# A change to a kernel

A Trainium2 kernel in raw Bass. Each change is traced through the code before it is run; then its result is given, and at the end why.

## The inputs

From the reference program:

~~~python
kernel_name = 'mk_gnn_resnorm_d2_gnn_r8_3cdf98'
~~~

The reference program's inputs, by name, type and shape:

~~~text
x: float32 [12500, 256]
src: int32 [200000]
dst: int32 [200000]
edge_type_64: int32 [200000]
L0_gnn_query_emb: float32 [256]
L0_gnn_Wq: float32 [256, 256]
L0_gnn_bq: float32 [256]
L0_gnn_Wk: float32 [256, 256]
L0_gnn_bk: float32 [256]
L0_gnn_Wv: float32 [256, 256]
L0_gnn_bv: float32 [256]
L0_gnn_rel_w: float32 [64, 64]
L0_gnn_Wo: float32 [256, 256]
L0_gnn_bo: float32 [256]
L0_gnn_gamma: float32 [256]
L0_gnn_beta: float32 [256]
L1_gnn_W1: float32 [256, 256]
L1_gnn_b1: float32 [256]
L1_gnn_W2: float32 [256, 256]
L1_gnn_b2: float32 [256]
L1_gnn_wa1: float32 [256]
L1_gnn_ba1: float32 [1]
L1_gnn_wa2: float32 [256]
L1_gnn_ba2: float32 [1]
~~~

## The kernel

This version passes the check below. Parts that the changes do not touch are left out, as marked.

~~~python
import concourse.bass as bass
from concourse import mybir
from contextlib import ExitStack
fp32 = mybir.dt.float32
bf16 = mybir.dt.bfloat16
i32 = mybir.dt.int32
ALU = mybir.AluOpType
ACT = mybir.ActivationFunctionType
AX = mybir.AxisListType
P = 128
N = 12500
E = 200000
D = 256
H = 4
DH = D // H
R = 64
NB = -(-N // P)
LAST_ROWS = N - (NB - 1) * P
T = -(-E // P)
U = 4
# ... lines 21 to 27 stand in the diff
DEEP = 8
ACT_STEPS = 2
G = -(-(T + NB - 1) // TURN) * V
QUARTER = G // 4
S = G * U
BANKS = -(-S // 512)
C = S // P
AW = D + H
XW = D + 4
LOGN = 18
FREE = 11
F = (1 << LOGN) // P
NODE_BITS = 14
NODE_MASK = (1 << NODE_BITS) - 1
KEY_BIAS = 1 << 30
PAD_NODE = NB * P - 1
EPS = 1e-5
LOWEST = -1.0e30
assert S % P == 0 and C * P >= T and PAD_NODE >= N and PAD_NODE < (1 << NODE_BITS) and NB <= P
# ... lines 47 to 58 left out
    def __init__(self, eng, sem, per_loop=0):
        self.eng, self.sem, self.per_loop, self.n, self.turn = eng, sem, per_loop, 0, 0
# ... lines 61 to 85 left out
def skewed(eng, stages, step=None):
    deepest = max(lag for lag, _ in stages)
    first = -(-(deepest + 4) // 4) * 4
    last = first + (NB - 1 - first) // 4 * 4
    def turn(i, w):
        for lag, stage in stages:
            if not isinstance(i, int) or 0 <= i - lag < NB:
# ... lines 93 to 102 left out
    for i in range(last, NB + deepest):
        turn(i, i % 4)
def rows_of(b):
    return LAST_ROWS if isinstance(b, int) and b == NB - 1 else P
def blocks_of(nc, eng, places, g):
    at = (g % QUARTER) * U
    return nc.values_load_multi_w_load_instructions(
        places[g // QUARTER * 32:g // QUARTER * 32 + 1, at:at + U], engines=[eng.engine], min_val=0, max_val=NB - 1,
        skip_runtime_bounds_check_because="the merged order of tiles and blocks ends at the last block")[1]
def gnn_kernel(nc, x, src, dst, edge_type, query, wq, bq, wk, bk, wv, bv, rel_w, wo, bo, gamma, beta,
               w1, b1, w2, b2, wa1, ba1, wa2, ba2, out):
    with ExitStack() as ctx:
        def sb(name, shape, dt=fp32):
            return ctx.enter_context(nc.sbuf_tensor(name, shape, dt))
        def dram(name, shape, dt=fp32):
            return nc.dram_tensor(name, shape, dt, kind="Internal").ap()
        t = {"spent": []}
        t["kv_rows"] = dram("kv_rows", (N, 2 * D))
        t["v_edges"] = dram("v_edges", (S * P, D))
# ... lines 122 to 127 stand in the diff
        t["ident_h"] = sb("ident_h", [P, P], bf16)
# ... lines 129 to 140 stand in the diff
            project(nc, t, query, wq, bq, wk, bk, wv, bv)
            build_steps(nc, t, 0)
            edge_scores(nc, t, rel_w)
            softmax_numerators(nc, t)
            aggregate(nc, t)
# ... lines 146 to 153 stand in the diff
    x, tab, ident, ones = t["x"], t["node_tab"], t["ident"], t["ones"]
    with ExitStack() as ctx:
        def sb(name, shape, dt=fp32):
            return ctx.enter_context(nc.sbuf_tensor(name, shape, dt))
        def sem(name):
            t["spent"].append(ctx.enter_context(nc.semaphore(name)))
            return t["spent"][-1]
        x_in = [sb(f"x_in{u}", [P, D]) for u in range(2)]
        enh = [sb(f"enh{u}", [P, 2, P]) for u in range(2)]
        kv_out = [sb(f"kv_out{u}", [P, 2 * D]) for u in range(2)]
        w_qkv = sb("w_qkv", [P, 2, 3 * D])
        b_qkv, b_rest = sb("b_qkv", [3 * D // P, P]), sb("b_rest", [3 * D // P, P])
        b_part = [sb(f"b_part{k}", [3 * D // P, P], bf16) for k in range(3)]
        b_parts = sb("b_parts", [3, 3 * D], bf16)
# ... lines 168 to 171 left out
        pbit = sb("pbit", [P, 8], i32)
        pid = sb("pid", [P, 1], i32)
        ps_xt = ctx.enter_context(nc.psum_tensor("ps_xt", [P, 2, P], fp32))
        ps_q = ctx.enter_context(nc.psum_tensor("ps_q", [P, D], fp32))
        ps_kv = [ctx.enter_context(nc.psum_tensor(f"ps_kv{u}", [P, 2 * D], fp32)) for u in range(2)]
# ... lines 177 to 185 left out
        block = ctx.enter_context(nc.Block())
        @block.sync
        def _(sp):
            sp.wait_ge(pads_set, 1)
            for n, a in enumerate((t["src"], t["dst"])):
# ... lines 191 to 193 left out
            for n, (w, b) in enumerate(((wq, bq), (wk, bk), (wv, bv))):
# ... lines 195 to 198 left out
            def load(b, u):
                r = rows_of(b)
                sp.dma_start(x_in[u][0:r, :], x[bass.ds(b * P, r), :]).then_inc(x_loaded[u], 16)
# ... lines 202 to 213 left out
        def _(pool):
# ... lines 215 to 233 left out
            def body(b, u):
                r = rows_of(b)
                pool.wait_ge(evacuated, b + 1)
                pool.dma_start(t["kv_rows"][bass.ds(b * P, r), :], kv_out[u][0:r, :]).then_inc(kv_stored[u], 16)
            block_pairs(pool, body)
            for u in range(2):
                pool.wait_ge(kv_stored[u], NB // 2 * 16)
        @block.scalar
        def _(act):
# ... lines 243 to 250 left out
            def evacuate(b, u):
# ... lines 252 to 256 left out
                nc.scalar.activation(kv_out[u][:, :], ps_kv[u][:, :], ACT.Copy).then_inc(evacuated, 1)
# ... lines 258 to 268 left out
            def transpose(b, u):
                pe.wait_ge(x_loaded[u], (b - u) * 8 + 16)
                for c in range(2):
                    last = nc.tensor.transpose(ps_xt[:, c, :], x_in[u][:, c * P:(c + 1) * P], ident[:, :])
                last.then_inc(xt_ready, 1)
# ... lines 274 to 321 left out
def build_steps(nc, t, layer):
    with ExitStack() as ctx:
        def sb(name, shape, dt=fp32):
            return ctx.enter_context(nc.sbuf_tensor(f"{name}_{layer}", shape, dt))
        def sem(name):
            t["spent"].append(ctx.enter_context(nc.semaphore(f"{name}_{layer}")))
            return t["spent"][-1]
        names = (("dst", "src", "edge_type"), ("key",))[layer]
        other, places = t[f"other{layer}"], t[f"places{layer}"]
        local = t["local1"] if layer else sb("local_made", [P, S])
# ... lines 332 to 335 left out
        partition = sb("partition", [P, 2])
# ... lines 337 to 339 left out
        before = sb("before", [P, C, 2, P], bf16)
# ... lines 341 to 350 left out
        nodes_set, what_turned, what_copied, stored = sem("nodes_set"), sem("what_turned"), sem("what_copied"), sem("steps_stored")
# ... lines 352 to 357 left out
        block = ctx.enter_context(nc.Block())
        @block.sync
        def _(sp):
# ... lines 361 to 374 left out
            sp.dma_start(t["local0_in"], local[:, :]).then_inc(stored, 16)
            for n in range(2):
                sp.wait_ge(what_copied, n + 1)
                sp.dma_start(t["what_rows"][n, :, :].rearrange("(c p) e -> p c e", p=P), turned_what[:, n, :, :]).then_inc(stored, 16)
            sp.wait_ge(stored, 3 * 16)
        @block.gpsimd
        def _(pool):
            step = Serial(pool, pool_step)
            if layer == 0:
                for n, pad in zip(names, (PAD_NODE, 0, 0)):
                    step(nc.gpsimd.memset(raw[n][:, full_c:C, :], pad))
                pool.sem_inc(pads_set, 1)
            step(nc.gpsimd.iota(iota_p[:, :], [[1, P]], base=P, channel_multiplier=0,
                                allow_small_or_imprecise_dtypes=True))
            step(nc.gpsimd.iota(partition[:, :], [[P, 2]], base=0, channel_multiplier=1,
                                allow_small_or_imprecise_dtypes=True))
            step(nc.gpsimd.memset(tile_end[:, 0, 0:1], -1.0))
            pool.sem_inc(ids_set, 1)
        @block.scalar
        def _(act):
            if layer == 0:
                act.wait_ge(edges_in, loads * 16)
                for a in arrays[1:]:
                    nc.scalar.copy(a[:, :, :].bitcast(fp32), a[:, :, :]).then_inc(far_ready, 1)
            for n, (v, chunks) in enumerate(fills):
                if v > 0:
                    into = what[:, 1, :] if v == 2 else other
                    act.wait_ge(val_ready, n + 1)
                    nc.scalar.copy(into[:, chunks[0] * P:(chunks[-1] + 1) * P].rearrange("p (c s) -> p c s", s=P),
                                   ps_val[n % BANKS][:, 0:len(chunks), :]).then_inc(val_left[n % BANKS], 1)
            for k in range(BANKS):
                act.wait_ge(val_left[k], len(range(k, len(fills), BANKS)))
            if layer == 0:
                for n in range(2):
                    act.wait_ge(what_turned, n + 1)
                    nc.scalar.copy(turned_what[:, n, :, :], ps_what[:, n, 0:C, :]).then_inc(what_copied, 1)
        @block.vector
        def _(dve):
# ... lines 413 to 415 left out
            if layer:
# ... lines 417 to 419 left out
            step(dve.tensor_scalar(tile_end[:, :, 1], last_block[:, :], partition[:, 0:1], None, ALU.add))
            step(dve.tensor_scalar(tile_end[:, 1:C, 0], tile_end[:, 0:C - 1, 1], -float(P), None, ALU.add))
            dve.tensor_tensor(before.rearrange("q c k s -> q (c k) s"), t["iota"][:, :].unsqueeze(1).broadcast_to([P, 2 * C, P]),
                              tile_end[:, :, :].rearrange("q c k -> q (c k)").unsqueeze(2).broadcast_to([P, 2 * C, P]), ALU.is_gt)\
                .then_inc(before_ready, 1)
            step(dve.tensor_copy(node[:, :, :].bitcast(fp32), node[:, :, :]))
            if layer:
                step(dve.tensor_scalar(raw["key"][:, :, :], raw["key"][:, :, :], NODE_MASK, None, ALU.bitwise_and))
                step(dve.tensor_copy(raw["key"][:, :, :].bitcast(fp32), raw["key"][:, :, :]))
            dve.wait_ge(tile_ready, 1)
            for k in range(2):
                step(dve.tensor_scalar(hit[:, :, k, :], ps_tile[:, 0:C, :], partition[:, k:k + 1], None, ALU.is_equal))
            dve.sem_inc(hit_ready, 1)
            step(dve.tensor_tensor(block_row[:, :, :], iota_p[:, :].unsqueeze(1).broadcast_to([P, C, P]), ps_tile[:, 0:C, :],
# ... lines 434 to 439 stand in the diff
            for n, (v, chunks) in enumerate(fills):
                if v == 0:
                    dve.wait_ge(val_ready, n + 1)
                    dve.scalar_tensor_tensor(local[:, chunks[0] * P:(chunks[-1] + 1) * P].rearrange("p (c s) -> p c s", s=P),
                                             block_row[:, chunks[0]:chunks[-1] + 1, :], -float(P),
                                             ps_val[n % BANKS][:, 0:len(chunks), :], ALU.mult, ALU.add).then_inc(val_left[n % BANKS], 1)
            for k in range(BANKS):
                dve.wait_ge(val_left[k], len(range(k, len(fills), BANKS)))
            if layer == 0:
                step(dve.tensor_scalar(what[:, 0, :], local[:, :], -1.0, float(P), ALU.max, ALU.min))
                dve.sem_inc(nodes_set, 1)
        @block.tensor
        def _(pe):
            pe.wait_ge(before_ready, 1)
            for j in range(BANKS):
                chunks = range(j * 4, min(C, j * 4 + 4))
# ... lines 456 to 460 left out
            if layer == 0:
                pe.wait_ge(far_ready, 2)
            for n, (v, chunks) in enumerate(fills):
# ... lines 464 to 471 left out
            if layer == 0:
                pe.wait_ge(tile_left, 1)
                pe.wait_ge(nodes_set, 1)
                for n in range(2):
                    for c in range(C):
                        last = nc.tensor.transpose(ps_what[:, n, c, :], what[:, n, c * P:(c + 1) * P], t["ident_h"][:, :])
                    last.then_inc(what_turned, 1)
def edge_scores(nc, t, rel_w):
    with ExitStack() as ctx:
        def sb(name, shape, dt=fp32):
            return ctx.enter_context(nc.sbuf_tensor(name, shape, dt))
        def pb(name, shape, dt=fp32):
            return ctx.enter_context(nc.psum_tensor(name, shape, dt))
        def sem(name):
            t["spent"].append(ctx.enter_context(nc.semaphore(name)))
            return t["spent"][-1]
        rel_in = sb("rel_in", [R, DH])
        rel_02 = sb("rel_02", [R, DH])
        rows = [sb(f"s_rows{u}", [P, U, 2 * D]) for u in range(KV_RING)]
        minus_p = sb("minus_p", [P, 1])
        apart = [sb(f"apart{u}", [P, 2, U, P], bf16) for u in range(SPREAD)]
        hot = [sb(f"hot{u}", [P, 2, U, P]) for u in range(2)]
# ... lines 494 to 496 left out
        rows_in, rows_used = [nc.alloc_semaphore(name=f"s_rows_in{u}") for u in range(KV_RING)], sem("s_rows_used")
        minus_ready, apart_ready, hot_ready = (sem(f"s_{n}") for n in ("minus_ready", "apart_ready", "hot_ready"))
        v_stored, spread_in = [sem(f"s_v_stored{u}") for u in range(KV_RING)], [sem(f"s_spread_in{u}") for u in range(SPREAD)]
        picked, picked_used, scored = sem("s_picked"), sem("s_picked_used"), sem("s_scored")
        keys, two_signs, ident = t["keys"], t["two_signs"], t["ident"]
# ... lines 502 to 505 left out
        block = ctx.enter_context(nc.Block())
        @block.sync
        def _(sp):
            sp.dma_start(rel_in[:, :], rel_w).then_inc(weights_in, 16)
            def spread(g):
                if g >= SPREAD:
                    sp.wait_ge(hot_ready, g - SPREAD + 1)
# ... lines 513 to 517 left out
            for g in range(G):
# ... lines 519 to 526 left out
                sp.wait_ge(rows_in[g % KV_RING], 16 * U * (g // KV_RING + 1))
                sp.dma_start(t["v_edges"][g * U * P:(g + 1) * U * P, :].rearrange("(k p) d -> p k d", p=P),
                             rows[g % KV_RING][:, :, D:2 * D]).then_inc(v_stored[g % KV_RING], 16)
            for u in range(KV_RING):
                sp.wait_ge(v_stored[u], 16 * len(range(u, G, KV_RING)))
            sp.wait_ge(local_in, 16)
        @block.gpsimd
        def _(pool):
            nc.gpsimd.iota(minus_p[:, :], [[1, 1]], base=0, channel_multiplier=-1,
                           allow_small_or_imprecise_dtypes=True).then_inc(minus_ready, 1)
            for g in range(G):
                if g >= KV_RING:
                    pool.wait_ge(scored, g - KV_RING + 1)
                    pool.wait_ge(v_stored[g % KV_RING], 16 * (g // KV_RING))
                for k in range(U):
                    pool.indirect_dma_start(out=rows[g % KV_RING][:, k, :], out_offset=None, in_=t["kv_rows"],
                                            in_offset=bass.IndirectOffsetOnAxis(ap=t["other0"][:, g * U + k:g * U + k + 1], axis=0))\
                        .then_inc(rows_in[g % KV_RING], 16)
        @block.scalar
        def _(act):
            act.wait_ge(weights_in, 16)
            nc.scalar.mul(rel_02[:, :], rel_in[:, :], 0.2).then_inc(rel_ready, 1)
            act.wait_ge(minus_ready, 1)
            for g in range(G):
                act.wait_ge(spread_in[g % SPREAD], 16 * (g // SPREAD + 1))
                nc.scalar.activation(apart[g % SPREAD][:, :, :, :], apart[g % SPREAD][:, :, :, :], ACT.Abs,
                                     bias=minus_p[:, 0:1]).then_inc(apart_ready, 1)
                act.wait_ge(apart_ready, g + 1)
                if g >= 2:
                    act.wait_ge(picked, g - 1)
                nc.scalar.activation(hot[g % 2][:, :, :, :], apart[g % SPREAD][:, :, :, :], ACT.Relu,
                                     scale=-1.0, bias=t["ones"][:, 0:1]).then_inc(hot_ready, 1)
                for f, (at, _) in enumerate(MERGES):
                    q = g - at - 4
                    if 0 <= q < 4:
                        act.wait_ge(flipped, 4 * f + q + 1)
                        nc.scalar.copy(pair[0][:, q * 512:(q + 1) * 512], ps_flip[:, q % 2, :]).then_inc(flip_copied, 1)
        @block.vector
        def _(dve):
            def halves(now, distance, first, end):
                return (z[:, first:end].rearrange("p (n two d) -> p n two d", two=2, d=distance) for z in (pair[now], pair[1 - now]))
            def merge():
                flips, done, now = 0, 0, MERGES[0][1]
                for k in range(FREE + 1, LOGN + 1):
                    for q in range(4):
# ... lines 572 to 574 left out
                        dve.tensor_scalar(v, v, two_signs[:, k - FREE - 1:k - FREE], None, ALU.mult).then_inc(to_flip, 1)
# ... lines 576 to 619 left out
            for g in range(G):
# ... lines 621 to 623 left out
                dve.wait_ge(rows_in[g % KV_RING], 16 * U * (g // KV_RING + 1))
# ... lines 625 to 627 left out
                dve.tensor_tensor(key, key, ps_q[g % 2][:, :, :], ALU.mult).then_inc(picked_used, 1)
                dve.wait_ge(picked_used, g + 1)
                dve.tensor_reduce(t["score"][:, g * U * H:(g + 1) * U * H].rearrange("p (k h) -> p k h", h=H), by_head, AX.X, ALU.add)\
# ... lines 631 to 633 left out
            dve.wait_ge(scored, G)
        @block.tensor
        def _(pe):
            pe.wait_ge(rel_ready, 1)
            for g in range(G):
                blocks = blocks_of(nc, pe, t["places0"], g)
                pe.wait_ge(hot_ready, g + 1)
# ... lines 641 to 658 left out
def softmax_numerators(nc, t):
    with ExitStack() as ctx:
        def sb(name, shape, dt=fp32):
            return ctx.enter_context(nc.sbuf_tensor(name, shape, dt))
        def sem(name):
            return ctx.enter_context(nc.semaphore(name))
        W = S * H
        tab = t["node_tab"]
        y, fwd, bwd = tab[:, 0:W], tab[:, W:2 * W], tab[:, 2 * W:3 * W]
        loc, valid, pen = (tab[:, 3 * W + k * S:3 * W + (k + 1) * S] for k in range(3))
        score = t["score"]
# ... lines 670 to 678 left out
        rows = [score[0:H, k * S:(k + 1) * S] for k in range(4)]
# ... lines 680 to 690 left out
        block = ctx.enter_context(nc.Block())
        @block.tensor
        def _(pe):
            ident = t["ident"]
# ... lines 695 to 725 left out
        def _(pool):
            pool.wait_ge(less_max, 1)
            nc.gpsimd.memset(tab[:, 2 * W:], 0.0)
        @block.scalar
        def _(act):
            act.wait_ge(loc_turned, 1)
            nc.scalar.copy(loc, ps_rows[:, 0:S]).then_inc(loc_copied, 1)
            for c in range(C):
                act.wait_ge(y_turned, c + 1)
                nc.scalar.copy(by_head(y)[:, c, :, :], ps_y[c % 2][:, :, :]).then_inc(y_copied, 1)
            act.wait_ge(differs_ready, 1)
            nc.scalar.activation(by_head(restart[:, 0:W])[:, :, :, 1:P], differs[:, :, 1:P].unsqueeze(2).broadcast_to([P, C, H, P - 1]),
                                 ACT.Copy, scale=LOWEST).then_inc(restart_ready, 1)
            for k in range(4):
                act.wait_ge(ends_turned, k + 1)
                nc.scalar.copy(rows[k], ps_rows[0:H, 0:S]).then_inc(ends_copied, 1)
            for c in range(C):
                act.wait_ge(w_turned, c + 1)
                nc.scalar.activation(score[:, c * P * H:(c + 1) * P * H].rearrange("p (s h) -> p h s", h=H), ps_y[c % 2][:, :, :],
                                     ACT.Exp).then_inc(w_copied, 1)
            act.wait_ge(w_copied, C)
# ... lines 747 to 803 left out
def aggregate(nc, t):
    with ExitStack() as ctx:
        def sb(name, shape, dt=fp32):
            return ctx.enter_context(nc.sbuf_tensor(name, shape, dt))
        def sem(name):
            return ctx.enter_context(nc.semaphore(name))
        tab = t["node_tab"]
        hot = [sb(f"a_hot{u}", [P, U, P]) for u in range(4)]
        terms = [sb(f"a_terms{u}", [P, U, AW]) for u in range(DEEP)]
        ps_sum = [ctx.enter_context(nc.psum_tensor(f"ps_sum{u}", [P, U, 512], fp32)) for u in range(2)]
        rows_in, act_weighed, pool_weighed = [sem(f"a_rows_in{u}") for u in range(DEEP)], sem("a_act_weighed"), sem("a_pool_weighed")
        hot_ready, summed, added = sem("a_hot_ready"), sem("a_summed"), sem("a_added")
        cleared = sem("a_cleared")
        block = ctx.enter_context(nc.Block())
        @block.sync
        def _(sp):
            for g in range(G):
                if g >= DEEP:
                    sp.wait_ge(summed, g - DEEP + 1)
                sp.dma_start(terms[g % DEEP][:, :, 0:D],
                             t["v_edges"][g * U * P:(g + 1) * U * P, :].rearrange("(k p) d -> p k d", p=P)).then_inc(rows_in[g % DEEP], 16)
        @block.gpsimd
        def _(pool):
            for spent in t["spent"]:
                pool.sem_clear(spent)
            for g in range(G):
                pool.wait_ge(rows_in[g % DEEP], 16 * (g // DEEP + 1))
                weight = t["score"][:, (g * U + ACT_STEPS) * H:(g + 1) * U * H].rearrange("p (k h) -> p k h", h=H)
                by_head = terms[g % DEEP][:, ACT_STEPS:U, 0:D].rearrange("p k (h d) -> p k h d", h=H)
                nc.gpsimd.tensor_tensor(by_head, by_head, weight.unsqueeze(3).broadcast_to([P, U - ACT_STEPS, H, DH]), ALU.mult)\
                    .then_inc(pool_weighed, 1)
        @block.scalar
        def _(act):
            for g in range(G):
                if g >= DEEP:
                    act.wait_ge(summed, g - DEEP + 1)
                nc.scalar.copy(terms[g % DEEP][:, :, D:AW],
                               t["score"][:, g * U * H:(g + 1) * U * H].rearrange("p (k h) -> p k h", h=H))
                act.wait_ge(rows_in[g % DEEP], 16 * (g // DEEP + 1))
                for k in range(ACT_STEPS):
                    for h in range(H):
                        head = terms[g % DEEP][:, k, h * DH:(h + 1) * DH]
                        at = (g * U + k) * H + h
                        last = nc.scalar.activation(head, head, ACT.Copy, scale=t["score"][:, at:at + 1])
                last.then_inc(act_weighed, 1)
        @block.vector
        def _(dve):
            def encode(g):
                if g >= 4:
                    dve.wait_ge(summed, g - 3)
                local = t["local0"][:, g * U:(g + 1) * U].unsqueeze(2).broadcast_to([P, U, P])
                dve.tensor_tensor(hot[g % 4][:, :, :], t["iota"][:, :].unsqueeze(1).broadcast_to([P, U, P]), local, ALU.is_equal)\
                    .then_inc(hot_ready, 1)
            def add(g):
                blocks = blocks_of(nc, dve, t["places0"], g)
                dve.wait_ge(summed, g + 1)
                for k in range(U):
                    acc = tab[:, bass.ds(blocks[k] * AW, AW)]
                    if g * U + k:
                        dve.wait_ge(added, g * U + k)
                    dve.tensor_tensor(acc, acc, ps_sum[g % 2][:, k, 0:AW], ALU.add).then_inc(added, 1)
            dve.memset(tab[:, 0:S * H], 0.0).then_inc(cleared, 1)
            dve.wait_ge(cleared, 1)
            for g in range(G):
                encode(g)
                if g >= LAG:
                    add(g - LAG)
            for g in range(G - LAG, G):
                add(g)
            dve.wait_ge(added, G * U)
        @block.tensor
        def _(pe):
            for g in range(G):
                pe.wait_ge(hot_ready, g + 1)
                pe.wait_ge(act_weighed, g + 1)
                pe.wait_ge(pool_weighed, g + 1)
                if g >= 2:
                    pe.wait_ge(added, (g - 1) * U)
                for k in range(U):
                    last = nc.tensor.matmul(ps_sum[g % 2][:, k, 0:AW], hot[g % 4][:, k, :], terms[g % DEEP][:, k, :],
                                            start=True, stop=True)
                last.then_inc(summed, 1)
def update_nodes(nc, t, wo, bo, gamma, beta, w1, b1, w2, b2, wa1, ba1, wa2, ba2):
    with ExitStack() as ctx:
        def sb(name, shape, dt=fp32):
            return ctx.enter_context(nc.sbuf_tensor(name, shape, dt))
        def ring(name, shape, n=4):
            return [sb(f"{name}{u}", shape) for u in range(n)]
        def pb(name, shape):
            return [ctx.enter_context(nc.psum_tensor(f"{name}{u}", shape, fp32)) for u in range(2)]
        def sem(name):
            return ctx.enter_context(nc.semaphore(name))
        tab, ident, ones_h = t["node_tab"], t["ident"], t["ones_h"]
        slots = tab[:, 0:NB * AW].rearrange("p (b w) -> p b w", w=AW)
        w_o, w_12 = sb("w_o", [P, 2, D]), sb("w_12", [P, 2, 2 * D])
        wide = {n: sb(f"wide_{n}", [P, D]) for n in ("gamma", "beta", "wa1", "wa2")}
# ... lines 900 to 915 left out
        z_over, x1_ready, a1_ready, xj_ready = (sem(f"n_{n}") for n in ("z_over", "x1_ready", "a1_ready", "xj_ready"))
# ... lines 917 to 920 left out
        block = ctx.enter_context(nc.Block())
# ... lines 922 to 924 left out
        def _(sp):
            for k, b in enumerate((bo, b1, b2)):
                sp.dma_start(b_row[2 * k:2 * k + 2, :], b.rearrange("(a n) -> a n", n=P)).then_inc(weights_in, 16)
            sp.dma_start(w_o[:, :, :], wo.rearrange("(c p) n -> p c n", p=P)).then_inc(weights_in, 16)
# ... lines 929 to 940 left out
            for n, a in (("gamma", gamma), ("beta", beta), ("wa1", wa1), ("wa2", wa2)):
                sp.dma_start(wide[n][:, :], a.partition_broadcast(P)).then_inc(weights_in, 16)
            for k, (w, a) in enumerate(((w1, ba1), (w2, ba2))):
                sp.dma_start(w_12[:, :, k * D:(k + 1) * D], w.rearrange("(c p) n -> p c n", p=P)).then_inc(weights_in, 16)
                sp.dma_start(ba[:, k:k + 1], a.partition_broadcast(P)).then_inc(weights_in, 16)
# ... lines 946 to 954 left out
            for u in range(4):
                sp.wait_ge(xj_stored[u], 16 * len(range(u, NB, 4)))
        @block.gpsimd
        def _(pool):
# ... lines 959 to 966 left out
            for b in range(NB):
# ... lines 968 to 970 left out
                nc.gpsimd.tensor_tensor(z[b % 4], y[b % 4], wide["gamma"][:, :], ALU.mult).then_inc(z_scaled, 1)
                pool.wait_ge(z_scaled, b + 1)
                nc.gpsimd.tensor_tensor(z[b % 4], z[b % 4], wide["beta"][:, :], ALU.add).then_inc(z_moved, 1)
                pool.wait_ge(z_moved, b + 1)
                nc.gpsimd.tensor_tensor(z[b % 4], z[b % 4], x_in[b % X_RING][:, :], ALU.add).then_inc(z_ready, 1)
        @block.scalar
        def _(act):
            act.wait_ge(pads_set, 5)
            def fifth(b):
# ... lines 980 to 983 left out
                nc.scalar.activation(hx[b % 4][:, 0:2 * D], ps_h[b % 2][:, :], ACT.Copy, scale=0.2).then_inc(fifth_ready, 1)
            def copy_x1_t(b):
# ... lines 986 to 988 left out
                nc.scalar.copy(x1_t[b % 4][:, :, :], ps_x1[b % 2][:, :, :]).then_inc(x1_t_ready, 1)
            def root_z(b):
                act.wait_ge(z_var, b + 1)
                nc.scalar.activation(small[b % 8][:, 18:19], small[b % 8][:, 15:16], ACT.Sqrt, bias=eps[:, 0:1]).then_inc(z_std, 1)
            def double(b):
                act.wait_ge(x1_ready, b + 1)
                nc.scalar.activation(tab[:, b * AW:b * AW + D], x1[b % 4], ACT.Copy, scale=2.0).then_inc(doubled, 1)
            def root_y(b):
                act.wait_ge(y_var, b + 1)
                nc.scalar.activation(small[b % 8][:, 16:17], small[b % 8][:, 13:14], ACT.Sqrt, bias=eps[:, 0:1]).then_inc(y_std, 1)
            def copy_msg_t(b):
# ... lines 1000 to 1002 left out
                nc.scalar.copy(msg_t[b % 4][:, :, :], ps_msg[b % 2][:, :, :]).then_inc(msg_t_ready, 1)
# ... lines 1004 to 1044 left out
        def _(dve):
            den = slots[:, :, D:AW]
            dve.tensor_scalar(alone[:, :].unsqueeze(2), den[:, :, 0:1], 0.0, None, ALU.is_equal).then_inc(over_ready, 1)
# ... lines 1048 to 1056 left out
            def row_sum1(b):
                dve.wait_ge(leaked, b + 1)
                h = hx[b % 4]
                dve.tensor_tensor_reduce(h[:, 0:D], h[:, 0:D], wide["wa1"][:, :], 1.0, 0.0, ALU.mult, ALU.add, t["a1_tab"][:, b:b + 1])\
                    .then_inc(a1_ready, 1)
            def add_x(b):
# ... lines 1063 to 1066 left out
                dve.tensor_tensor(y[b % 4], ps_o[b % 2][:, :], x_in[b % X_RING][:, :], ALU.add).then_inc(y_ready, 1)
# ... lines 1068 to 1070 left out
            def divide(b):
                if b >= 4:
                    dve.wait_ge(msg_turned, b - 3)
                dve.tensor_tensor(msg[b % 4].rearrange("p (h d) -> p h d", h=H), tab[:, b * AW:b * AW + D].rearrange("p (h d) -> p h d", h=H),
                                  over[:, b, :].unsqueeze(2).broadcast_to([P, H, DH]), ALU.mult).then_inc(divided, 1)
# ... lines 1076 to 1087 left out
            def row_sum2(b):
                dve.wait_ge(a1_ready, b + 1)
                h = hx[b % 4]
                dve.tensor_tensor_reduce(h[:, 0:D], h[:, D:2 * D], wide["wa2"][:, :], 1.0, 0.0, ALU.mult, ALU.add, h[:, 2 * D:2 * D + 1])\
                    .then_inc(xj_ready, 1)
            def normalise_z(b):
# ... lines 1094 to 1097 left out
                dve.tensor_scalar(x1[b % 4], z[b % 4], small[b % 8][:, 14:15], small[b % 8][:, 19:20], ALU.subtract, ALU.mult)\
                    .then_inc(x1_ready, 1)
            def normalise_y(b):
                dve.wait_ge(y_over, b + 1)
                dve.tensor_scalar(y[b % 4], y[b % 4], small[b % 8][:, 12:13], small[b % 8][:, 17:18], ALU.subtract, ALU.mult)\
# ... lines 1103 to 1106 left out
            def fill_alone(b):
                dve.wait_ge(divided, b + 1)
                dve.wait_ge(v_loaded[b % 4], 16 * (b // 4 + 1))
                dve.scalar_tensor_tensor(msg[b % 4], v_in[b % 4][:, :], alone[:, b:b + 1], msg[b % 4], ALU.mult, ALU.add).then_inc(msg_ready, 1)
            for i in range(NB + 10):
                for lag, work in ((9, leak), (2, add_x), (5, z_spread), (0, divide), (9, row_sum1), (6, invert_z), (3, invert_y), (2, y_spread),
                                  (5, z_variance), (9, row_sum2), (6, normalise_z), (3, normalise_y), (2, y_variance), (0, fill_alone)):
                    if live(i - lag):
                        work(i - lag)
            dve.wait_ge(a1_ready, NB)
            dve.tensor_scalar(t["a1_tab"][:, :], t["a1_tab"][:, :], ba[:, 0:1], ba[:, 1:2], ALU.add, ALU.add)
            dve.wait_ge(xj_ready, NB)
def attend(nc, t):
    with ExitStack() as ctx:
        def sb(name, shape, dt=fp32):
            return ctx.enter_context(nc.sbuf_tensor(name, shape, dt))
        def sem(name):
# ... lines 1124 to 1231 stand in the diff
            return ctx.enter_context(nc.semaphore(name))
        tab = t["node_tab"]
        y = [ctx.enter_context(nc.sbuf_tensor(f"f_y{u}", [P, D], fp32)) for u in range(8)]
        small = [ctx.enter_context(nc.sbuf_tensor(f"f_small{u}", [P, 16], fp32)) for u in range(8)]
        eps, eps_set = ctx.enter_context(nc.sbuf_tensor("f_eps", [P, 1], fp32)), sem("f_eps_set")
        stored = [sem(f"f_stored{u}") for u in range(8)]
        spread, var_ready, std_ready, over_ready, normed = (sem(f"f_{n}") for n in ("spread", "var", "std", "over", "normed"))
        block = ctx.enter_context(nc.Block())
        def live(b):
            return 0 <= b < NB
        @block.sync
        def _(sp):
            for b in range(0, NB, 2):
                sp.wait_ge(normed, b + 1)
                r = rows_of(b)
                sp.dma_start(t["out"][b * P:b * P + r, :], y[b % 8][0:r, :]).then_inc(stored[b % 8], 16)
            for u in range(0, 8, 2):
                sp.wait_ge(stored[u], 16 * len(range(u, NB, 8)))
        @block.scalar
        def _(act):
            act.wait_ge(eps_set, 1)
            def root(b):
                act.wait_ge(var_ready, b + 1)
                nc.scalar.activation(small[b % 8][:, 8:9], small[b % 8][:, 7:8], ACT.Sqrt, bias=eps[:, 0:1]).then_inc(std_ready, 1)
            def store(b):
                if b % 2:
                    act.wait_ge(normed, b + 1)
                    r = rows_of(b)
                    act.dma_start(t["out"][b * P:b * P + r, :], y[b % 8][0:r, :]).then_inc(stored[b % 8], 16)
            for i in range(NB + 3):
                for lag, work in ((0, root), (3, store)):
                    if live(i - lag):
                        work(i - lag)
            for u in range(1, 8, 2):
                act.wait_ge(stored[u], 16 * len(range(u, NB, 8)))
        @block.vector
        def _(dve):
            dve.memset(eps[:, :], EPS).then_inc(eps_set, 1)
            def measure(b):
                dve.bn_stats(small[b % 8][:, 0:6], tab[:, b * AW:b * AW + D]).then_inc(spread, 1)
# ... lines 1272 to 1274 left out
            def normalise(b):
                dve.wait_ge(over_ready, b + 1)
                if b >= 8:
                    dve.wait_ge(stored[b % 8], 16 * (b // 8))
                dve.tensor_scalar(y[b % 8][:, :], tab[:, b * AW:b * AW + D], small[b % 8][:, 6:7], small[b % 8][:, 9:10],
                                  ALU.subtract, ALU.mult).then_inc(normed, 1)
            def variance(b):
                dve.wait_ge(spread, b + 1)
# ... lines 1283 to 1287 left out
            dve.wait_ge(normed, NB)
# ... lines 1289 to 1305 left out
~~~

## The check

Each version is built for the chip and then run in the instruction-level simulator with its race detector on. The run must end, and the outputs must be finite and agree with the reference within bounds. A version can fail by a data race, a semaphore race, a deadlock, NaN or inf, wrong values, a read of memory that it has not written, or a refusal by the build. The simulator fills memory that was never written with NaN and refuses most reads of bytes that still belong to an earlier tile.

## Change 1, to the kernel above

~~~diff
--- before.py
+++ after.py
@@ -21,7 +21,8 @@
 V = 4
 TURN = U * V
 LAG = 2
-RING = 6
+RING = 14
+ATT_RING = 8
 KV_RING = 5
 SPREAD = 3
 X_RING = 6
@@ -122,6 +123,7 @@
         t["xj_rows"] = dram("xj_rows", (N, XW))
         t["what_rows"] = dram("what_rows", (2, S, P), bf16)
         t["local0_in"] = dram("local0_in", (P, S))
+        t["a1_rows"] = dram("a1_rows", (S, P))
         t["sorted_keys"] = dram("sorted_keys", (1 << LOGN,), i32)
         t["node_tab"] = sb("node_tab", [P, NB * AW])
         t["ident"] = sb("ident", [P, P])
@@ -129,12 +131,12 @@
         t["iota"] = sb("iota", [P, P])
         t["ones"] = sb("ones", [P, P])
         t["ones_h"] = sb("ones_h", [P, P], bf16)
-        t["other0"] = sb("other0", [P, S], i32)
-        t["places0"] = sb("places0", [P, S // 4], i32)
-        t["score"] = sb("score", [P, S * H])
         t["a1_tab"] = sb("a1_tab", [P, NB])
         t["x"], t["src"], t["dst"], t["edge_type"], t["out"] = x, src, dst, edge_type, out
         with ExitStack() as layer0:
+            t["other0"] = layer0.enter_context(nc.sbuf_tensor("other0", [P, S], i32))
+            t["places0"] = layer0.enter_context(nc.sbuf_tensor("places0", [P, S // 4], i32))
+            t["score"] = layer0.enter_context(nc.sbuf_tensor("score", [P, S * H], fp32))
             t["keys"] = [layer0.enter_context(nc.sbuf_tensor(f"keys{u}", [P, F], i32)) for u in range(2)]
             t["two_signs"] = layer0.enter_context(nc.sbuf_tensor("two_signs", [P, 8], fp32))
             t["local0"] = t["keys"][0][:, 0:S].bitcast(fp32)
@@ -146,8 +148,11 @@
         t["other1"] = sb("other1", [P, S], i32)
         t["local1"] = sb("local1", [P, S])
         t["places1"] = sb("places1", [P, S // 4], i32)
-        build_steps(nc, t, 1)
-        update_nodes(nc, t, wo, bo, gamma, beta, w1, b1, w2, b2, wa1, ba1, wa2, ba2)
+        t["block_hot"] = sb("block_hot", [P, S])
+        with ExitStack() as middle:
+            t["score"] = middle.enter_context(nc.sbuf_tensor("scratch", [P, 16 * D], fp32))
+            build_steps(nc, t, 1)
+            update_nodes(nc, t, wo, bo, gamma, beta, w1, b1, w2, b2, wa1, ba1, wa2, ba2)
         attend(nc, t)
         finish(nc, t)
 def project(nc, t, query, wq, bq, wk, bk, wv, bv):
@@ -434,6 +439,8 @@
                                    ALU.subtract))
             dve.sem_inc(tile_left, 1)
             row = block_row[:, :, :].rearrange("p c s -> p (c s)")
+            if layer:
+                step(dve.tensor_scalar(t["block_hot"][:, :], row, partition[:, 0:1], None, ALU.is_equal))
             for quarter in range(4):
                 step(dve.tensor_copy(places[32 * quarter:32 * quarter + 1, :],
                                      row[32 * quarter:32 * quarter + 1, quarter * S // 4:(quarter + 1) * S // 4]))
@@ -1124,108 +1131,89 @@
             return ctx.enter_context(nc.semaphore(name))
         tab = t["node_tab"]
         rows = [sb(f"t_rows{u}", [P, U, XW]) for u in range(RING)]
-        hot = [sb(f"t_hot{u}", [P, U, P]) for u in range(4)]
-        node_hot = [sb(f"t_node_hot{u}", [P, U, P]) for u in range(2)]
-        hot_att = [sb(f"t_hot_att{u}", [P, U, P]) for u in range(2)]
-        logit = [sb(f"t_logit{u}", [P, U]) for u in range(2)]
-        att = [sb(f"t_att{u}", [P, U]) for u in range(2)]
-        ps_hot = ctx.enter_context(nc.psum_tensor("ps_hot", [P, U, P], fp32))
-        ps_a1 = [ctx.enter_context(nc.psum_tensor(f"ps_a1{u}", [P, U], fp32)) for u in range(2)]
-        ps_sum = [ctx.enter_context(nc.psum_tensor(f"ps_xsum{u}", [P, U, D], fp32)) for u in range(2)]
-        rows_in = [sem(f"t_rows_in{u}") for u in range(RING)]
-        hot_ready, turned, turned_copied, a1_ready = sem("t_hot_ready"), sem("t_turned"), sem("t_turned_copied"), sem("t_a1_ready")
-        logit_ready, att_ready, hot_att_ready, summed, added = sem("logit_ready"), sem("att_ready"), sem("hot_att_ready"), sem("t_summed"), sem("t_added")
+        att = [sb(f"t_att{u}", [P, U, P]) for u in range(ATT_RING)]
+        a1_stage, a1_steps = sb("t_a1_stage", [NB, P]), sb("t_a1_steps", [P, C, P])
+        ps_sum = [ctx.enter_context(nc.psum_tensor(f"ps_xsum{u}", [P, U, D], fp32)) for u in range(4)]
+        ps_a1 = ps_sum[3][0:NB, 0, 0:P]
+        ps_steps = [ps_sum[u][:, :, :].rearrange("p k (two e) -> p (k two) e", e=P) for u in range(2)]
+        halves = ((0, 8), (8, C))
+        rows_in, a1_in = [sem(f"t_rows_in{u}") for u in range(RING)], [sem(f"t_a1_in{u}") for u in range(ATT_RING)]
+        a1_turned, a1_staged, a1_spread, a1_copied, a1_stored = (sem(f"t_a1_{n}") for n in ("turned", "staged", "spread", "copied", "stored"))
+        att_ready, hot_att_ready, summed, added = sem("att_ready"), sem("hot_att_ready"), sem("t_summed"), sem("t_added")
         block = ctx.enter_context(nc.Block())
+        @block.sync
+        def _(sp):
+            for n, (lo, hi) in enumerate(halves):
+                sp.wait_ge(a1_copied, n + 1)
+                sp.dma_start(t["a1_rows"][lo * P:hi * P, :].rearrange("(c p) e -> p c e", p=P), a1_steps[:, lo:hi, :]).then_inc(a1_stored, 16)
+            sp.wait_ge(a1_stored, 2 * 16)
+            for g in range(G):
+                if g >= ATT_RING:
+                    sp.wait_ge(summed, (g - ATT_RING + 1) * U)
+                sp.dma_start(att[g % ATT_RING][:, :, :].rearrange("p k e -> p (k e)"),
+                             t["a1_rows"][g * U:(g + 1) * U, :].rearrange("k e -> (k e)").partition_broadcast(P)).then_inc(a1_in[g % ATT_RING], 16)
         @block.gpsimd
         def _(pool):
             for g in range(G):
                 if g >= RING:
-                    pool.wait_ge(summed, g - RING + 1)
+                    pool.wait_ge(summed, (g - RING + 1) * U)
                 for k in range(U):
                     pool.indirect_dma_start(out=rows[g % RING][:, k, :], out_offset=None, in_=t["xj_rows"],
                                             in_offset=bass.IndirectOffsetOnAxis(ap=t["other1"][:, g * U + k:g * U + k + 1], axis=0))\
                         .then_inc(rows_in[g % RING], 16)
         @block.scalar
         def _(act):
-            def weigh(g):
-                act.wait_ge(logit_ready, g + 1)
-                nc.scalar.activation(att[g % 2][:, :], logit[g % 2][:, :], ACT.Sigmoid).then_inc(att_ready, 1)
-                act.wait_ge(att_ready, g + 1)
-                if g >= 2:
-                    act.wait_ge(summed, g - 1)
+            act.wait_ge(a1_turned, 1)
+            nc.scalar.copy(a1_stage[:, :], ps_a1).then_inc(a1_staged, 1)
+            for n, (lo, hi) in enumerate(halves):
+                act.wait_ge(a1_spread, n + 1)
+                nc.scalar.copy(a1_steps[:, lo:hi, :], ps_steps[n][:, 0:hi - lo, :]).then_inc(a1_copied, 1)
+            for g in range(G):
+                act.wait_ge(a1_in[g % ATT_RING], 16 * (g // ATT_RING + 1))
+                act.wait_ge(rows_in[g % RING], 16 * U * (g // RING + 1))
                 for k in range(U):
-                    last = nc.scalar.activation(hot_att[g % 2][:, k, :], hot[g % 4][:, k, :], ACT.Copy, scale=att[g % 2][:, k:k + 1])
-                last.then_inc(hot_att_ready, 1)
-            for g in range(G):
-                act.wait_ge(turned, g + 1)
-                if g >= 2:
-                    act.wait_ge(a1_ready, g - 1)
-                nc.scalar.copy(node_hot[g % 2][:, :, :], ps_hot[:, :, :]).then_inc(turned_copied, 1)
-                if g:
-                    weigh(g - 1)
-            weigh(G - 1)
+                    last = nc.scalar.activation(att[g % ATT_RING][:, k, :], att[g % ATT_RING][:, k, :], ACT.Sigmoid,
+                                                bias=rows[g % RING][:, k, D:D + 1])
+                last.then_inc(att_ready, 1)
         @block.vector
         def _(dve):
-            def encode(g):
-                if g >= 4:
-                    dve.wait_ge(hot_att_ready, g - 3)
-                local = t["local1"][:, g * U:(g + 1) * U].unsqueeze(2).broadcast_to([P, U, P])
-                dve.tensor_tensor(hot[g % 4][:, :, :], t["iota"][:, :].unsqueeze(1).broadcast_to([P, U, P]), local, ALU.is_equal)\
-                    .then_inc(hot_ready, 1)
-            def add_logits(g):
-                dve.wait_ge(rows_in[g % RING], 16 * U * (g // RING + 1))
-                dve.wait_ge(a1_ready, g + 1)
-                dve.tensor_tensor(logit[g % 2][:, :], ps_a1[g % 2][:, :], rows[g % RING][:, :, D], ALU.add).then_inc(logit_ready, 1)
-            def add(g):
-                blocks = blocks_of(nc, dve, t["places1"], g)
-                dve.wait_ge(summed, g + 1)
+            def weigh(g, k):
+                if k == 0:
+                    dve.wait_ge(att_ready, g + 1)
+                w = att[g % ATT_RING][:, k, :]
+                dve.scalar_tensor_tensor(w, t["iota"][:, :], t["local1"][:, g * U + k:g * U + k + 1], w, ALU.is_equal, ALU.mult)\
+                    .then_inc(hot_att_ready, 1)
+            def add(g, k, block):
+                acc = tab[:, bass.ds(block * AW, D)]
+                dve.wait_ge(summed, g * U + k + 1)
+                if g * U + k:
+                    dve.wait_ge(added, g * U + k)
+                dve.tensor_tensor(acc, acc, ps_sum[g % 4][:, k, :], ALU.add).then_inc(added, 1)
+            for g in range(G + 3):
+                if g >= 3:
+                    blocks = blocks_of(nc, dve, t["places1"], g - 3)
                 for k in range(U):
-                    acc = tab[:, bass.ds(blocks[k] * AW, D)]
-                    if g * U + k:
-                        dve.wait_ge(added, g * U + k)
-                    dve.tensor_tensor(acc, acc, ps_sum[g % 2][:, k, :], ALU.add).then_inc(added, 1)
-            encode(0)
-            encode(1)
-            for g in range(G):
-                if g + 2 < G:
-                    encode(g + 2)
-                add_logits(g)
-                if g >= LAG:
-                    add(g - LAG)
-            for g in range(G - LAG, G):
-                add(g)
+                    if g < G:
+                        weigh(g, k)
+                    if g >= 3:
+                        add(g - 3, k, blocks[k])
             dve.wait_ge(added, G * U)
         @block.tensor
         def _(pe):
-            def turn_hot(g):
-                pe.wait_ge(hot_ready, g + 1)
-                if g:
-                    pe.wait_ge(turned_copied, g)
+            nc.tensor.transpose(ps_a1, t["a1_tab"][:, :], t["ident"][:, :]).then_inc(a1_turned, 1)
+            pe.wait_ge(a1_staged, 1)
+            for n, (lo, hi) in enumerate(halves):
+                for c in range(lo, hi):
+                    last = nc.tensor.matmul(ps_steps[n][:, c - lo, :], t["block_hot"][0:NB, c * P:(c + 1) * P], a1_stage[:, :], start=True, stop=True)
+                last.then_inc(a1_spread, 1)
+            pe.wait_ge(a1_copied, 2)
+            for g in range(G):
                 for k in range(U):
-                    last = nc.tensor.transpose(ps_hot[:, k, :], hot[g % 4][:, k, :], t["ident"][:, :])
-                last.then_inc(turned, 1)
-            def sum_up(g):
-                pe.wait_ge(hot_att_ready, g + 1)
-                if g >= 2:
-                    pe.wait_ge(added, (g - 1) * U)
-                for k in range(U):
-                    last = nc.tensor.matmul(ps_sum[g % 2][:, k, :], hot_att[g % 2][:, k, :], rows[g % RING][:, k, 0:D], start=True, stop=True)
-                last.then_inc(summed, 1)
-            turn_hot(0)
-            for g in range(G):
-                blocks = blocks_of(nc, pe, t["places1"], g)
-                if g + 1 < G:
-                    turn_hot(g + 1)
-                pe.wait_ge(turned_copied, g + 1)
-                if g >= 2:
-                    pe.wait_ge(logit_ready, g - 1)
-                for k in range(U):
-                    last = nc.tensor.matmul(ps_a1[g % 2][:, k:k + 1], node_hot[g % 2][:, k, :],
-                                            t["a1_tab"][:, bass.ds(blocks[k], 1)], start=True, stop=True)
-                last.then_inc(a1_ready, 1)
-                if g:
-                    sum_up(g - 1)
-            sum_up(G - 1)
+                    pe.wait_ge(hot_att_ready, g * U + k + 1)
+                    if g >= 4:
+                        pe.wait_ge(added, (g - 4) * U + k + 1)
+                    nc.tensor.matmul(ps_sum[g % 4][:, k, :], att[g % ATT_RING][:, k, :], rows[g % RING][:, k, 0:D], start=True, stop=True)\
+                        .then_inc(summed, 1)
 def finish(nc, t):
     with ExitStack() as ctx:
         def sem(name):
~~~

### Trace

1. The diff, hunk by hunk.
 - Constants: `RING` goes from 6 to 14, and `ATT_RING = 8` is new.
 - DRAM: `a1_rows` (S, P) is new.
 - SBUF lifetimes: `other0`, `places0` and `score` move into `layer0`.
 - `block_hot` [P, S] is new. A `scratch` [P, 16*D] named `t["score"]` lives in `middle` around `build_steps` layer 1 and `update_nodes`.
 - `build_steps`: one added DVE step writes `block_hot` when `layer` is set.
 - `attend` is rewritten. It has `att` ×8, `a1_stage`, `a1_steps`, and four `ps_sum` of [P, 4, 256]. Its semaphores include `a1_in` ×8, five `a1_*`, and per-step `summed`, `hot_att_ready` and `added`. A new `sync` program is added.

2. Constants: NB = 98, T = 1563, G = ceil(1660/16)·4 = 416, S = 1664, C = 13, AW = XW = 260. `halves` is (0,8),(8,13).

3. Does SBUF hold `attend`? In bytes per partition:
 - `node_tab` 101920; three fp32 [P,P] 1536; two bf16 512; `a1_tab` 392. Sum 104360.
 - `other1`, `local1` and `block_hot` 6656 each, `places1` 1664. Running sum 125992.
 - `rows` 14·4160 = 58240, `att` 8·2048 = 16384, `a1_stage` 512, `a1_steps` 6656. Total 207784.
 
 The Trainium skill gives about 208 KiB usable, 212992. About 5200 bytes remain, so it fits. In the middle phase, 6656 + 16384 replace 34944 bytes (`score` 26624, `other0` 6656, `places0` 1664), a net drop.

4. Is 16·D enough for the users of `t["score"]`? The views made in `update_nodes` are in omitted lines. `y`, `z`, `x1` and `msg`, four of D each, would use exactly 16·D. The printed lines show no overrun.

5. `block_hot`: `row` holds block numbers (it is copied straight into `places`), and `partition[:, 0:1]` is the partition index. The step follows the write of `block_row` and is Serial. `block_hot[b, s]` is 1 where step s belongs to block b. It is written before `attend` opens its own Block. Sound.

6. The a1 preparation.
 - PE transposes `a1_tab` [128, 98] into `ps_sum[3][0:98, 0, 0:128]`. ACT copies it after `a1_turned` and increments `a1_staged`.
 - PE then multiplies with K = 98, M = 128, N = 128. The output [s, e] is the a1 value of node e in step s's block.
 - Chunks 0–7 fill both banks of `ps_sum[0]`, and 8–12 go into `ps_sum[1]`. ACT reads half 0 while PE writes half 1, in different banks.
 - `pe.wait_ge(a1_copied, 2)` precedes the first sum.
 - Could padding nodes bring NaN? The removed matmul contracted whole `a1_tab` columns too, so in the passing version those values had to be finite.

7. The DRAM trip: both stores share `a1_stored`, and the only wait is for 32, the full count of both. The load at g = 415 reads rows 1660–1663, inside S. The broadcast gives `att[p,k,e]` = a1 of node e on every partition, 512 values on both sides.

8. Slot reuse.
 - SP at g = 8 waits `summed` ≥ 4: PE has finished all of group 0, the last reader of `att[0]`. At g = 415 it waits 408·4, the end of group 407, whose slot 7 matches.
 - Pool at g = 14 waits `summed` ≥ 4, again group 0. ACT's bias read of `rows` comes before PE's through `att_ready` and `hot_att_ready`.
 - `rows_in` reaches 64 per turn, `a1_in` 16. No count is shared by two uses in flight.

9. Values: ACT forms sigmoid(a1[e] + rows[p, D]) in place. DVE's `scalar_tensor_tensor` forms (iota == local1)·w, with the operand order already used for `local`. This equals the old one-hot times attention. The operands are fp32 in SBUF starting at partition 0, which is legal.

10. Can it deadlock? DVE iteration g does weigh(g,k), then add(g−3,k). That add needs PE (g−3,k), which needs weigh(g−3,k), three iterations back, and add(g−7,k), four back. weigh(g) needs the load of g, which needs group g−8 summed. At the end, g = 416..418 run adds only, and the last add needs `summed` = 1664. No cycle.

11. The PSUM traffic of the main loop. Each `ps_sum[u]` step takes 256·4 = 1024 bytes, so steps 0 and 1 share one 2 KiB bank, and 2 and 3 the next. `summed` is now incremented per step, and add waits only `dve.wait_ge(summed, g * U + k + 1)`. Question: may DVE read step 0 while PE writes step 1 of the same bank?

12. Take group 0. add(0,0) waits `summed` ≥ 1, which is PE step (0,0). PE step (0,1) waits `hot_att_ready` ≥ 2, met in DVE iteration 0, and has no `added` wait because g < 4. add(0,0) runs in iteration 3. Nothing makes PE (0,1) precede or follow it.

 A middle group, 100: PE (100,1) waits `hot_att_ready` ≥ 402, reached in iteration 100, and `added` ≥ 96·4+2 = 386, reached in iteration 99. add(100,0) in iteration 103 waits `summed` ≥ 401, while PE (100,1) produces 402. They are unordered again. The same holds for k = 2 against 3, and in the last group.

13. Does the opposite direction close? PE (g,0) against add(g−4,1): PE needs weigh(g,0) in iteration g, and add(g−4,1) lies in iteration g−1 on the same in-order queue. Weigh's increment follows it, so this side is closed. The forward pair of step 12 has no such line.

14. Is this pair a hazard although the columns differ? The Trainium skill's PSUM page says a TensorE write and a VectorE read in the same bank and quadrant collide even at disjoint columns, and that guarding must be by bank and quadrant. Both accesses span all partitions. The removed code waited for the whole group's matmuls before any add, and held PE until the group's adds were done, so it had no such pair. In practice PE usually runs about three groups ahead of the adds, so a collision in time may be rare. The missing order remains.

15. Weighing. Space, deadlock, slot reuse and arithmetic all close. The unordered pair on one PSUM bank, PE step k+1 against DVE's add of step k for even k, recurs in every group. The forecast is a data race reported as a bank conflict. The doubt is whether the detector works by order or by actual overlap in time.

Verdict before the run: it fails with a data race (chance of passing: 40 in 100).

### Result

The version failed with a data race.

~~~text
PsumBankConflict: PSUM bank conflict (core 0): DVE READ(ps_xsum0) and the earlier PE WRITE(ps_xsum0) both use PSUM bank 0, partitions 0-31, and nothing orders them: the earlier instruction is PE instruction #7358 and engine DVE is only synchronized with PE instructions through #7357.
Prior Instruction I-98137 :  PE Matmult wait:S[hot_att_ready]>=2 out=[dt.float32@ps_xsum0_set+256:[[1024, 128], [1, 256]]] in=[dt.float32@t_rows0_set+260:[[1040, 128], [1, 256]], dt.float32@t_att0_set+128:[[512, 128], [1, 128]]] start_tensor_calc=True stop_tensor_calc=True tile_size=(128, 128) tile_position=(0, 0)  update:S[t_summed]++1
Current Instruction I-77343 : DVE TensorTensor out=[dt.float32@node_tab_set:R[DVE_tmp_77348][[25480, 128], [1, 256]]] in=[dt.float32@node_tab_set:R[DVE_tmp_77348][[25480, 128], [1, 256]], dt.float32@ps_xsum0_set:[[1024, 128], [1, 256]]] op=AluOpType.add  update:S[t_added]++1
~~~

## Trying a fix

Steps 11, 12 and 14 found it: PE #7358, behind `hot_att_ready` >= 2, writes `ps_xsum0` at +256; the DVE add reading bank 0 is ordered only through #7357. Each add must await its bank's second matmul; the return wait should count both adds too.

~~~diff
--- before.py
+++ after.py
@@ -1186,5 +1186,5 @@
             def add(g, k, block):
                 acc = tab[:, bass.ds(block * AW, D)]
-                dve.wait_ge(summed, g * U + k + 1)
+                dve.wait_ge(summed, g * U + k // 2 * 2 + 2)
                 if g * U + k:
                     dve.wait_ge(added, g * U + k)
@@ -1212,5 +1212,5 @@
                     pe.wait_ge(hot_att_ready, g * U + k + 1)
                     if g >= 4:
-                        pe.wait_ge(added, (g - 4) * U + k + 1)
+                        pe.wait_ge(added, (g - 4) * U + k // 2 * 2 + 2)
                     nc.tensor.matmul(ps_sum[g % 4][:, k, :], att[g % ATT_RING][:, k, :], rows[g % RING][:, k, 0:D], start=True, stop=True)\
                         .then_inc(summed, 1)
~~~

Adds 0 and 1 now wait for both matmuls of their bank, as do 2 and 3; PE rewrites a bank only after both its adds, explicitly. No deadlock appears: the add of group g runs in iteration g+3, both weighs in iteration g, and the required older adds by iteration g-1. The largest count stays 1664. The remaining risk is a later fault or wrong values that the early stop hid. Chance of passing: 85 in 100.

The patched version passed the check.

The pass confirms the first hunk's cure: each `add` comes after both matmuls of its bank. The second hunk spells out an order that step 13 already found closed; neither hunk was run alone. What is given up is the overlap of an even step's add with the odd step's matmul in that bank. Per-step counting otherwise stays. The printed code shows no other place to mend; the patched version was not run on a chip.

## Why change 1 failed

The rule is the one on the Trainium skill's PSUM page: a TensorE write and a VectorE read of one bank and quadrant must be ordered, even at disjoint columns. Before the change, `summed` counted whole groups, so every add came after all of its group's matmuls, and PE waited for all adds of the group that last used the buffer. A run on a chip could go wrong too: that page reports `PSUM_COLLISION` and wrong reads where the two overlap in time.

The trace in hindsight. The forecast was right, by the true cause. Steps 11 and 12 decided it. The recount agrees: 207784 bytes, 386, 401, 402, 408·4 and 1664. Step 13 holds: `add(g-4,2)` waits on `added` for `add(g-4,1)`, and `weigh(g,0)` comes later on DVE. Step 15's doubt is settled: the message objects to missing order ("nothing orders them"). Step 4 rested on left-out views of the scratch; the patched version keeps that scratch and passed.

To carry over. When a semaphore that counted whole groups of matmuls is split to count single steps, work out which steps share a 2 KiB PSUM bank, and check that a reader of one step is ordered, before or after, against the matmuls of the others in the same bank and quadrant. Here the reader waits for them.
